# A change to a kernel

A Trainium2 kernel in raw Bass. Each change is traced through the code before it is run; then its result is given, and at the end why.

## The inputs

From the reference program:

~~~python
kernel_name = 'mk_prb_d2_jaxref_r8_0b889a'
~~~

The reference program's inputs, by name, type and shape:

~~~text
L0_attn_x: float32 [4, 512, 256]
L0_attn_Wz: float32 [256, 256]
L0_attn_bz: float32 [256]
L0_attn_Wn: float32 [256, 256]
L0_attn_bn: float32 [256]
L0_ffn_router_w: float32 [8, 256]
L0_ffn_gate_w: float32 [8, 256, 176]
L0_ffn_up_w: float32 [8, 256, 176]
L0_ffn_down_w: float32 [8, 176, 256]
L0_ffn_s_gate_w: float32 [256, 352]
L0_ffn_s_gate_b: float32 [352]
L0_ffn_s_up_w: float32 [256, 352]
L0_ffn_s_up_b: float32 [352]
L0_ffn_s_down_w: float32 [352, 256]
L0_ffn_s_down_b: float32 [256]
L1_attn_W_DKV_w: float32 [64, 256]
L1_attn_W_DKV_b: float32 [64]
L1_attn_W_UK_w: float32 [2048, 64]
L1_attn_W_UK_b: float32 [2048]
L1_attn_W_UV_w: float32 [2048, 64]
L1_attn_W_UV_b: float32 [2048]
L1_attn_W_KR_w: float32 [64, 128]
L1_attn_W_KR_b: float32 [64]
L1_attn_W_DQ_w: float32 [192, 256]
L1_attn_W_DQ_b: float32 [192]
L1_attn_W_UQ_w: float32 [2048, 192]
L1_attn_W_UQ_b: float32 [2048]
L1_attn_W_QR_w: float32 [64, 128]
L1_attn_W_QR_b: float32 [64]
L1_attn_W_O_w: float32 [256, 2048]
L1_attn_W_O_b: float32 [256]
L1_ffn_w_router: float32 [8, 256]
L1_ffn_wg: float32 [8, 640, 256]
L1_ffn_wu: float32 [8, 640, 256]
L1_ffn_wd: float32 [8, 256, 640]
L1_ffn_sg: float32 [2, 640, 256]
L1_ffn_su: float32 [2, 640, 256]
L1_ffn_sd: float32 [2, 256, 640]
~~~

## The kernel

This version passes the check below. Parts that the changes do not touch are left out, as marked.

~~~python
from contextlib import ExitStack
import concourse.bass as bass
from concourse import mybir
F32 = mybir.dt.float32
F32R = mybir.dt.float32r
I32 = mybir.dt.int32
U32 = mybir.dt.uint32
ALU = mybir.AluOpType
ACT = mybir.ActivationFunctionType
AX = mybir.AxisListType
P = 128
BATCH, SEQ, DIM = 4, 512, 256
TOKENS = BATCH * SEQ
NT = TOKENS // P
TPC = SEQ // P
KD = DIM // P
E = 8
TOPK = 2
# ... lines 19 to 36 left out
    def sb(self, name, shape, dt=F32):
        t = self.stack.enter_context(self.nc.sbuf_tensor(name, shape, dt))
        return t
# ... lines 40 to 107 left out
def norm_route_tensor(pe, G, n, ps):
# ... lines 109 to 127 left out
        last = pe.transpose(ps[:, 4, t * E:(t + 1) * E], n.logitsT[:, t * P:(t + 1) * P], G.ident[0:E, 0:E])
# ... lines 129 to 132 left out
    pe.matmul(ps[:, 6, 0:P], G.ones[:, :], flat, start=True, stop=True).then_inc(n.rank_done, 1)
    pe.wait_ge(n.ranks_read, 1)
def norm_route_scalar(act, G, n, ps, softmax):
    act.wait_ge(n.varp_ready, 1)
    act.activation(n.std[:, :], n.varp[:, :], ACT.Sqrt).then_inc(n.std_ready, 1)
    for g in range(PAIRS):
        act.wait_ge(n.tr_done, g + 1)
        act.activation(G.xT_hi[:, :, g * 256:(g + 1) * 256],
                       ps[:, g % 4, :].rearrange("p (k c) -> p k c", k=KD), ACT.Copy).then_inc(n.hi_done, 1)
    for i in range(BATCH):
        act.wait_ge(n.logitsT_done, i + 1)
        act.activation(n.logitsT[:, i * SEQ:(i + 1) * SEQ], ps[0:E, 4 + i, :], ACT.Copy).then_inc(n.logitsT_up, 1)
# ... lines 145 to 150 left out
def norm_route_vector(dve, G, n, ps, x, x_landed, softmax):
# ... lines 152 to 155 left out
    dve.tensor_tensor(n.rw_lo[:, :, :], n.rw[:, :, :], n.rw_hi[:, :, :], ALU.subtract).then_inc(n.rw_split, 1)
# ... lines 157 to 172 left out
    for t in range(NT):
        dve.tensor_scalar(n.xn[:, t, :], x[:, t, :], n.mv[:, t, 0:1], n.rstd[:, t:t + 1],
                          ALU.subtract, ALU.mult).then_inc(n.xn_ready, 1)
    for g in range(PAIRS):
        dve.wait_ge(n.tr_done, g + 1)
        dve.wait_ge(n.hi_done, g + 1)
        dve.tensor_tensor(G.xT_lo[:, :, g * 256:(g + 1) * 256], ps[:, g % 4, :].rearrange("p (k c) -> p k c", k=KD),
                          G.xT_hi[:, :, g * 256:(g + 1) * 256], ALU.subtract).then_inc(n.lo_done, 1)
    wide = [P, NT, E]
    def each(a):
        return a.unsqueeze(2).to_broadcast(wide)
    if softmax:
# ... lines 185 to 187 left out
        dve.tensor_tensor(n.probs[:, :, :], lg, each(n.rmax[:, :]), ALU.subtract).then_inc(n.rmax_ready, 1)
# ... lines 189 to 252 left out
        self.L, self.I, self.rows, self.n = L, hidden, rows, hidden // rows
# ... lines 254 to 285 left out
def rsync(sp, R, sorted_x, sorted_y, first):
    def load(i, k):
# ... lines 288 to 291 left out
        sp.dma_start(R.xg[:, k % 2, :], sorted_x[bass.ds(row, P), :]).then_inc(R.x_in[k % 2], 16)
    def store(i, k):
# ... lines 294 to 296 left out
        sp.dma_start(sorted_y[bass.ds(row, P), :], R.y[:, k % 2, :]).then_inc(R.y_stored[k % 2], 16)
# ... lines 298 to 310 left out
def rtensor(pe, G, R, W, ps, eid_ready, weights_landed):
    wide, down0 = 2 * R.I, KD * 2 * R.I
# ... lines 313 to 322 left out
    def gate_up(i, k):
        e = expert(i, k)
        at = pe.snap(e * R.stride)
# ... lines 326 to 343 left out
    def down(i, k):
        e = expert(i, k)
        at = pe.snap(e * R.stride)
# ... lines 347 to 349 left out
        for c in range(R.n):
            last = pe.matmul(ps[:, 7, 0:DIM], R.hT[:, k % 2, c * P:(c + 1) * P],
                             W[0:R.rows, bass.ds(at + (down0 + c * DIM), DIM)], start=(c == 0), stop=(c == R.n - 1))
# ... lines 353 to 371 left out
def rscalar(act, R, ps):
    gw = R.banks // 2 if R.banks > 1 else 1
    def x_up(i, k):
        act.wait_ge(R.x_tr, 2 * i + (k + 1))
        act.activation(R.xT[:, k % 2, :], ps[:, 4, 0:DIM], ACT.Copy).then_inc(R.x_up, 1)
# ... lines 377 to 382 left out
    def y_up(i, k):
# ... lines 384 to 386 left out
        act.activation(R.y[:, k % 2, :], ps[:, 7, 0:DIM], ACT.Copy).then_inc(R.y_up, 1)
# ... lines 388 to 401 left out
def rvector(dve, R, ps):
    gw = R.banks // 2 if R.banks > 1 else 1
    def h(i, k):
# ... lines 405 to 409 left out
        dve.tensor_tensor(dst, up, s, ALU.mult).then_inc(R.h_done, 1)
    def h_up(i, k):
        dve.wait_ge(R.h_tr, 2 * i + (k + 1))
        n = min(R.n, 4)
        if R.n > 4:
            dve.tensor_copy(R.hT[:, k % 2, 4 * P:R.n * P], ps[0:R.rows, 6, 0:(R.n - 4) * P])
        dve.tensor_copy(R.hT[:, k % 2, 0:n * P], ps[0:R.rows, 5, 0:n * P]).then_inc(R.h_up, 1)
# ... lines 417 to 422 left out
def gather_gpsimd(pool, G, R, sorted_y, first, second, gathered):
    for u in range(2):
        pool.wait_ge(R.y_stored[u], 16 * ((MAX_TILES + 1 - u) // 2))
    for t in range(NT):
        for r, dst in enumerate((first, second)):
            pool.indirect_dma_start(dst[:, t, :], None, sorted_y[:, :],
                                    bass.IndirectOffsetOnAxis(ap=G.slot[:, r, t:t + 1], axis=0)
                                    ).then_inc(gathered[t // TPC], 16)
def combine_vector(dve, G, acc, first, second, gathered, summed, added, g):
    dve.wait_ge(gathered[g], 16 * TOPK * TPC)
    dve.wait_ge(added, g + 2)
    for t in range(g * TPC, (g + 1) * TPC):
        dve.scalar_tensor_tensor(out=acc[:, t, :], in0=first[:, t, :], scalar=G.weight[:, 0, t:t + 1],
                                 in1=acc[:, t, :], op0=ALU.mult, op1=ALU.add).then_inc(summed, 1)
        dve.wait_ge(summed, 2 * t + 1)
        dve.scalar_tensor_tensor(out=acc[:, t, :], in0=second[:, t, :], scalar=G.weight[:, 1, t:t + 1],
                                 in1=acc[:, t, :], op0=ALU.mult, op1=ALU.add).then_inc(summed, 1)
class LoopChain:
    def __init__(self, engine, sem, i, per):
        self.engine, self.sem, self.i, self.per, self.k = engine, sem, i, per, 0
# ... lines 443 to 448 left out
def split_gpsimd(pool, raw, hi, lo, landed, steps, count):
# ... lines 450 to 453 left out
    pool.tensor_tensor(lo, raw, hi, ALU.subtract).then_inc(steps, 1)
    return count + 2
def make_constants(nc, c, G):
    G.ident = c.sb("ident", [P, P])
    G.tri = c.sb("tri", [P, P])
    G.upper = c.sb("upper", [P, P], F32R)
    G.ones = c.sb("ones", [P, P], F32R)
    G.fones = c.sb("fones", [P, NT])
    G.zeros = c.sb("zeros", [P, DIM])
    G.eiota_i = c.sb("eiota_i", [P, NT, E], I32)
    G.eiota = c.sb("eiota", [P, NT, E])
    G.mult_i = c.sb("mult_i", [P, NT], I32)
    G.mult128 = c.sb("mult128", [P, NT])
    G.tiota_i = c.sb("tiota_i", [1, MAX_TILES], I32)
    G.tiota = c.sb("tiota", [1, MAX_TILES])
    G.weight = c.sb("weight", [P, TOPK, NT])
    G.slot = c.sb("slot", [P, TOPK, NT], U32)
    G.eid = c.sb("eid", [1, MAX_TILES], I32)
    filled, made = c.sem("filled"), c.sem("made")
    with nc.Block() as block:
        @block.gpsimd
        def _(pool):
            pool.memset(G.ident[:, :], 0.0).then_inc(filled, 1)
            pool.memset(G.tri[:, :], 1.0).then_inc(filled, 1)
            pool.memset(G.ones[:, :].bitcast(F32), 1.0).then_inc(filled, 1)
# ... lines 479 to 484 left out
            pool.affine_select(out=G.ident[:, :], in_=G.ident[:, :], compare_op=ALU.not_equal, fill=1.0, base=0,
# ... lines 486 to 494 left out
def layer0(nc, G, ps, A, sorted_x, sorted_y, x_dram):
    with ExitStack() as stack:
        c = Ctx(nc, stack)
        hidden = c.sb("hidden", [P, (KD + len(S0)) * SEQ])
        h, hf = (hidden[:, a * SEQ:b * SEQ].rearrange("p (k c) -> p k c", k=b - a)
                 for a, b in ((0, KD), (KD, KD + len(S0))))
        n = NormRoute(c, 0, hidden[0:E, 0:TOKENS])
        R = Routed(c, 0, I0, C0, 1)
# ... lines 503 to 509 left out
        z, keep, s = (raw[:, i * KD * SEQ:(i + 1) * KD * SEQ].rearrange("p (k c) -> p k c", k=KD) for i in range(3))
# ... lines 511 to 514 left out
        sb = c.sb("sgu_b", [P, 2 * len(S0)])
        db, db_hi, db_lo = (c.sb(f"db_{s}", [1, DIM], d) for s, d in (("w", F32), ("hi", F32R), ("lo", F32R)))
        hs_hi, hs_lo = (c.sb(f"sh_{s}", [P, len(S0), SEQ], F32R) for s in ("hi", "lo"))
        x_landed = [c.sem(f"x_landed{i}") for i in range(BATCH)]
        (gw_in, gb_in, su_in, sd_in, sb_in, db_in, experts_in, zeroed, wsplit, gru_free, gru_mm, gates_done, gru_chain,
         gru_h, gate_done, up_done, silu_done, hf_done, hhi_done, hs_split, htr_done, down_done, bias_ready, summed) = (
            c.sem(f"{s}_0") for s in ("gw_in", "gb_in", "su_in", "sd_in", "sb_in", "db_in", "experts_in", "zeroed", "wsplit",
                              "gru_free", "gru_mm", "gates_done", "gru_chain", "gru_h", "gate_done", "up_done",
                              "silu_done", "hf_done", "hhi_done", "hs_split", "htr_done", "down_done", "bias_ready",
                              "summed"))
        gathered = [c.sem(f"gathered0_{g}") for g in range(BATCH)]
# ... lines 526 to 530 left out
        with nc.Block() as block:
            @block.sync
            def _(sp):
                for i in range(BATCH):
                    sp.dma_start(x[:, i * TPC:(i + 1) * TPC, :],
                                 x_dram[i * SEQ:(i + 1) * SEQ, :].rearrange("(t p) d -> p t d", p=P)
# ... lines 537 to 544 left out
                sp.dma_start(sorted_x.rearrange("(p a) d -> p a d", p=P),
                             G.zeros[:, :].unsqueeze(1).to_broadcast([P, MAX_TILES, DIM])).then_inc(zeroed, 16)
                sp.dma_start(W[:, :], A["e0"]).then_inc(experts_in, 16)
                rsync(sp, R, sorted_x, sorted_y, (n.scattered, 16 * TOPK * NT))
            @block.gpsimd
            def _(pool):
# ... lines 551 to 556 left out
                gather_gpsimd(pool, G, R, sorted_y, first, second, gathered)
            @block.tensor
            def _(pe):
                norm_route_tensor(pe, G, n, ps)
                pe.wait_ge(wsplit, 8)
                def sequence(i):
                    pe.wait_ge(gru_free, i + 1)
                    for m in range(4):
                        for k in range(KD):
                            w2 = [w[:, k, m * P:(m + 1) * P] for w in (gw_hi, gw_lo)]
                            x2 = [a[:, k, bass.ds(SEQ * i, SEQ)] for a in (G.xT_hi, G.xT_lo)]
# ... lines 568 to 571 left out
                    for ci, rows in enumerate(S0):
                        if ci == 2:
                            pe.wait_ge(hf_done, 3 * i + 1)
                        for part, bank, done in ((0, GATE[ci], gate_done), (SI0, UP[ci], up_done)):
                            for k in range(KD):
                                w2 = [w[:, k, part + ci * P:part + ci * P + rows] for w in (su_hi, su_lo)]
                                x2 = [a[:, k, bass.ds(SEQ * i, SEQ)] for a in (G.xT_hi, G.xT_lo)]
                                for q, (a, b) in enumerate(split_passes(w2, x2)):
                                    last = pe.matmul(ps[0:rows, bank, :], a, b, start=(k == 0 and q == 0),
                                                     stop=(k == KD - 1 and q == 2))
                            last.then_inc(done, 1)
                    pe.wait_ge(gru_h, 2 * i + 2)
                    pe.wait_ge(hf_done, 3 * i + 2)
                    for j in range(TPC):
                        for e in range(KD):
                            last = pe.transpose(ps[:, 4 + j // 2, (j % 2) * DIM + e * P:(j % 2) * DIM + (e + 1) * P],
                                                h[:, e, j * P:(j + 1) * P], G.ident[:, :])
                    last.then_inc(htr_done, 1)
                    pe.wait_ge(hs_split, 3 * i + 3)
                    for j in range(TPC):
                        out = ps[:, j // 2, (j % 2) * DIM:(j % 2 + 1) * DIM]
                        pe.matmul(out, G.ones[0:1, :], db_hi[:, :], start=True, stop=False)
                        pe.matmul(out, G.ones[0:1, :], db_lo[:, :], start=False, stop=False)
                        for ci, rows in enumerate(S0):
                            h2 = [a[0:rows, ci, j * P:(j + 1) * P] for a in (hs_hi, hs_lo)]
                            w2 = [w[0:rows, ci, :] for w in (sd_hi, sd_lo)]
# ... lines 598 to 609 left out
            def _(act):
# ... lines 611 to 613 left out
                def sequence(i):
                    for e in range(KD):
                        act.wait_ge(gru_mm, 4 * i + (e + 1))
                        act.activation(z[:, e, :], ps[:, e, :], ACT.Sigmoid, bias=gb[:, e:e + 1]
                                       ).then_inc(gates_done, 1)
                        act.activation(keep[:, e, :], ps[:, e, :], ACT.Sigmoid, bias=gbn[:, e:e + 1], scale=-1.0
                                       ).then_inc(gates_done, 1)
                    for e in range(KD):
                        act.wait_ge(gru_mm, 4 * i + (e + 3))
                        act.activation(s[:, e, :], ps[:, KD + e, :], ACT.Sigmoid, bias=gb[:, KD + e:KD + e + 1]
                                       ).then_inc(gates_done, 1)
                    def silu(ci):
                        rows = S0[ci]
                        act.wait_ge(gate_done, 3 * i + (ci + 1))
                        act.activation(hf[0:rows, ci, :], ps[0:rows, GATE[ci], :], ACT.Silu,
                                       bias=sb[0:rows, ci:ci + 1]).then_inc(silu_done, 1)
                    def round_h(ci):
                        rows = S0[ci]
                        act.wait_ge(hf_done, 3 * i + (ci + 1))
                        act.activation(hs_hi[0:rows, ci, :], hf[0:rows, ci, :], ACT.Copy).then_inc(hhi_done, 1)
# ... lines 634 to 645 left out
            def _(dve):
# ... lines 647 to 650 left out
                dve.tensor_scalar(gbn[:, :], gb[:, 0:2], -1.0, None, ALU.mult).then_inc(bias_ready, 1)
                dve.tensor_scalar(gb05[:, :], gb[:, 2:4], 0.5, None, ALU.add).then_inc(bias_ready, 1)
                dve.wait_ge(bias_ready, 2)
                def sequence(i):
                    link = LoopChain(dve, gru_chain, i, 5)
                    def gru(e):
# ... lines 657 to 659 left out
                        link(dve.tensor_tensor(z[:, e, :], z[:, e, :], s[:, e, :], ALU.mult))
                        dve.tensor_tensor_scan(h[:, e, :], keep[:, e, :], z[:, e, :], 0.5, ALU.mult,
                                               ALU.add).then_inc(gru_h, 1)
                    def shared(ci):
                        rows = S0[ci]
                        dve.wait_ge(up_done, 3 * i + (ci + 1))
                        dve.wait_ge(silu_done, 3 * i + (ci + 1))
                        dve.scalar_tensor_tensor(out=hf[0:rows, ci, :], in0=ps[0:rows, UP[ci], :],
                                                 scalar=sb[0:rows, 3 + ci:4 + ci], in1=hf[0:rows, ci, :],
                                                 op0=ALU.add, op1=ALU.mult).then_inc(hf_done, 1)
                    def rest(ci):
                        rows = S0[ci]
                        dve.wait_ge(hhi_done, 3 * i + (ci + 1))
                        dve.tensor_tensor(hs_lo[0:rows, ci, :], hf[0:rows, ci, :], hs_hi[0:rows, ci, :],
                                          ALU.subtract).then_inc(hs_split, 1)
# ... lines 675 to 683 left out
                    link(dve.tensor_tensor(acc_flat[:, bass.ds(CHUNK * i, CHUNK)], ps_flat[:, 4 * 512:6 * 512],
                                           x_flat[:, bass.ds(CHUNK * i, CHUNK)], ALU.add))
                    dve.wait_ge(down_done, i + 1)
                    dve.tensor_tensor(acc_flat[:, bass.ds(CHUNK * i, CHUNK)], ps_flat[:, 0:2 * 512],
                                      acc_flat[:, bass.ds(CHUNK * i, CHUNK)], ALU.add).then_inc(gru_free, 1)
# ... lines 689 to 693 left out
                combine_vector(dve, G, G.acc, first, second, gathered, summed, gru_free, 0)
                sequence(EARLY + 1)
                for g in range(1, BATCH):
                    combine_vector(dve, G, G.acc, first, second, gathered, summed, gru_free, g)
def layer1_shared(nc, G, ps, A, sorted_x):
    with ExitStack() as stack:
        c = Ctx(nc, stack)
        n = NormRoute(c, 1)
        NC = I1 // C1
        wide, down0, stride = 2 * I1, KD * 2 * I1, KD * 2 * I1 + NC * DIM
        raw = c.sb("s1_raw", [P, stride])
        w_hi, w_lo = c.sb("s1_hi", [P, stride], F32R), c.sb("s1_lo", [P, stride], F32R)
        hf = c.sb("s1_h", [P, 2, SEQ])
        hs_hi, hs_lo = c.sb("s1_hs_hi", [P, NC, SEQ], F32R), c.sb("s1_hs_lo", [P, NC, SEQ], F32R)
# ... lines 708 to 711 left out
        half = stride // 2
        with nc.Block() as block:
# ... lines 714 to 720 left out
            def _(pool):
                split_gpsimd(pool, raw[:, :], w_hi[:, :], w_lo[:, :], raw_in, wsplit, 0)
                scatter_gpsimd(pool, G, n, sorted_x)
                pool.wait_ge(n.scattered, 16 * TOPK * NT)
# ... lines 725 to 736 left out
            def _(pe):
                norm_route_tensor(pe, G, n, ps)
                for j in range(NSH):
                    pe.wait_ge(wsplit, 2 + 2 * j)
                    with pe.Fori(j * BATCH, (j + 1) * BATCH) as i:
                        for ci in range(NC):
                            pe.wait_ge(hf_done, NC * i + (ci + 1))
                            for part, bank, done in ((0, 2 * (ci % 2), gate_done), (I1, 2 * (ci % 2) + 1, up_done)):
                                for k in range(KD):
                                    at = k * wide + part + ci * P
                                    w2 = [w[:, at:at + P] for w in (w_hi, w_lo)]
                                    x2 = [a[:, k, bass.ds(SEQ * i - SEQ * BATCH * j, SEQ)]
# ... lines 749 to 752 left out
                                last.then_inc(done, 1)
# ... lines 754 to 759 left out
            def _(act):
                norm_route_scalar(act, G, n, ps, False)
                for j in range(NSH):
                    if j > 0:
                        act.wait_ge(down_done, j * BATCH)
                        act.wait_ge(raw_in, 16 * (j + 1))
                        act.activation(w_hi[:, 0:half], raw[:, 0:half], ACT.Copy).then_inc(round_done, 1)
                        act.activation(w_hi[:, half:stride], raw[:, half:stride], ACT.Copy).then_inc(round_done, 1)
                    with act.Fori(j * BATCH, (j + 1) * BATCH) as i:
# ... lines 769 to 773 left out
                        def round_h(ci):
                            act.wait_ge(hf_done, NC * i + (ci + 3))
                            act.activation(hs_hi[:, ci, :], hf[:, ci % 2, :], ACT.Copy).then_inc(hhi_done, 1)
# ... lines 777 to 783 left out
            def _(dve):
# ... lines 785 to 787 left out
                for j in range(NSH):
                    if j > 0:
                        dve.wait_ge(round_done, 1)
                        dve.tensor_tensor(w_lo[:, 0:half], raw[:, 0:half], w_hi[:, 0:half], ALU.subtract
                                          ).then_inc(wsplit, 1)
                        dve.wait_ge(round_done, 2)
                        dve.tensor_tensor(w_lo[:, half:stride], raw[:, half:stride], w_hi[:, half:stride],
                                          ALU.subtract).then_inc(wsplit, 1)
                    with dve.Fori(j * BATCH, (j + 1) * BATCH) as i:
                        def product(ci):
                            dve.wait_ge(up_done, NC * i + (ci + 1))
                            dve.wait_ge(silu_done, NC * i + (ci + 1))
                            dve.tensor_tensor(hf[:, ci % 2, :], ps[:, 2 * (ci % 2) + 1, :], hf[:, ci % 2, :], ALU.mult
                                              ).then_inc(hf_done, 1)
                        def rest(ci):
                            dve.wait_ge(hhi_done, NC * i + (ci + 1))
                            dve.tensor_tensor(hs_lo[:, ci, :], hf[:, ci % 2, :], hs_hi[:, ci, :], ALU.subtract
# ... lines 805 to 811 left out
                        tiles = G.acc[:, bass.ds(TPC * i - TPC * BATCH * j, TPC), :]
# ... lines 813 to 816 left out
        R = Routed(c, 1, I1, C1, 4)
# ... lines 818 to 838 left out
HEADS, HD = 16, 128
QC, KVC = 192, 64
QR = [96, 97]
HP = HEADS // 2
HALF = 2
SCALE = float(HD) ** -0.5
def attention(nc, G, ps, A, sorted_y, out_dram, stored):
    with ExitStack() as stack:
        c = Ctx(nc, stack)
        N_hi, N_lo = (c.sb(f"N_{s}", [QR[1], 2, HEADS * KVC], F32R) for s in ("hi", "lo"))
        U_hi, U_lo = (c.sb(f"U_{s}", [QR[1], 2, HEADS], F32R) for s in ("hi", "lo"))
        M = c.sb("M", [P, HP, DIM])
# ... lines 851 to 853 left out
        dk_hi, dk_lo = (c.sb(f"dk_{s}", [P, KD, 2 * KVC], F32R) for s in ("hi", "lo"))
        dq_b, dk_b = c.sb("dq_b", [QR[0], 2]), c.sb("dk_b", [P, 1])
        with ExitStack() as first:
            f = Ctx(nc, first)
            uq = f.sb("uq", [P, HEADS, QC + 1])
            uk = f.sb("uk", [P, HEADS, KVC + 1])
            uv = f.sb("uv", [P, HEADS, KVC])
            wo = f.sb("wo", [P, HEADS, DIM])
            uv_b, o_b = f.sb("uv_b", [P, HEADS]), f.sb("o_b", [1, DIM])
            dq, dk = f.sb("dq", [P, KD, QC]), f.sb("dk", [P, KD, 2 * KVC])
# ... lines 864 to 866 left out
        ckv = [c.sb(f"ckv_{s}", [P, TOKENS], F32R) for s in ("hi", "lo")]
        vall = c.sb("vall", [P, 2, NT, KVC], F32R)
# ... lines 869 to 871 left out
        G.U = (U_hi, U_lo)
        project_latents(nc, G, ps, cq, ckv, vall, v1, v0, qb, onesrow, obias, (dq_hi, dq_lo), (dk_hi, dk_lo), dq_b, dk_b)
        attend(nc, c, G, ps, sorted_y, out_dram, stored, (N_hi, N_lo), M, cq, ckv, vall, v1, v0, qb)
def absorb(nc, c, G, ps, A, N_hi, N_lo, U_hi, U_lo, M, obias, onesrow, dq_hi, dq_lo, dk_hi, dk_lo, dq_b, dk_b,
# ... lines 876 to 880 left out
    with nc.Block() as block:
# ... lines 882 to 895 left out
        def _(pool):
# ... lines 897 to 901 left out
            pool.tensor_tensor(dq_lo[:, :, :], dq[:, :, :], dq_hi[:, :, :], ALU.subtract).then_inc(dsplit, 1)
            pool.tensor_tensor(dk_lo[:, :, :], dk[:, :, :], dk_hi[:, :, :], ALU.subtract).then_inc(dsplit, 1)
            pool.wait_ge(dsplit, 2)
        @block.tensor
        def _(pe):
            pe.wait_ge(q_in, 32)
            for g in range(HEADS // GH):
                if g >= 2:
                    pe.wait_ge(n_lo, 2 * (g - 1))
                for ch in range(2):
                    rows, at = QR[ch], ch * QR[0]
                    for h in range(GH):
                        last = pe.matmul(ps[0:rows, 2 * (g % 2) + ch, h * (KVC + 1):(h + 1) * (KVC + 1)],
                                         uq[:, GH * g + h, at:at + rows], uk[:, GH * g + h, :], start=True, stop=True)
# ... lines 916 to 931 left out
        def _(act):
            for g in range(HEADS // GH):
                for ch in range(2):
                    act.wait_ge(n_mm, 2 * g + ch + 1)
                    src = ps[0:QR[ch], 2 * (g % 2) + ch, 0:GH * (KVC + 1)].rearrange("p (h c) -> p h c", h=GH)
                    dst = N_hi[0:QR[ch], ch, :].rearrange("p (h c) -> p h c", c=KVC)[:, GH * g:GH * (g + 1), :]
                    act.activation(dst, src[:, :, 0:KVC], ACT.Copy).then_inc(n_hi, 1)
                    act.activation(U_hi[0:QR[ch], ch, GH * g:GH * (g + 1)], src[:, :, KVC], ACT.Copy).then_inc(n_hi, 1)
        @block.vector
        def _(dve):
            for g in range(HEADS // GH):
                for ch in range(2):
                    dve.wait_ge(n_hi, 2 * (2 * g + ch + 1))
                    src = ps[0:QR[ch], 2 * (g % 2) + ch, 0:GH * (KVC + 1)].rearrange("p (h c) -> p h c", h=GH)
                    hi = N_hi[0:QR[ch], ch, :].rearrange("p (h c) -> p h c", c=KVC)[:, GH * g:GH * (g + 1), :]
                    lo = N_lo[0:QR[ch], ch, :].rearrange("p (h c) -> p h c", c=KVC)[:, GH * g:GH * (g + 1), :]
                    dve.tensor_tensor(U_lo[0:QR[ch], ch, GH * g:GH * (g + 1)], src[:, :, KVC],
                                      U_hi[0:QR[ch], ch, GH * g:GH * (g + 1)], ALU.subtract)
                    dve.tensor_tensor(lo, src[:, :, 0:KVC], hi, ALU.subtract).then_inc(n_lo, 1)
            for p in range(HP):
                dve.wait_ge(m_mm, p + 1)
                for r in range(2):
                    a, b = r * KVC, (r + 1) * KVC
# ... lines 955 to 959 left out
def project_latents(nc, G, ps, cq, ckv, vall, v1, v0, qb, onesrow, obias, dq, dk, dq_b, dk_b):
    with ExitStack() as stack:
        c = Ctx(nc, stack)
        (ob_mm, ob_up, ob_add, ckv_mm, cq_mm, ckv_hi, ckv_lo, cq_hi, cq_lo, ones_set, tr_mm, vall_hi, vall_lo, qbT_mm,
         qbT_up, qb_mm, qb_up) = (c.sem(f"{s}_pl") for s in (
             "ob_mm", "ob_up", "ob_add", "ckv_mm", "cq_mm", "ckv_hi", "ckv_lo", "cq_hi", "cq_lo", "ones_set", "tr_mm",
             "vall_hi", "vall_lo", "qbT_mm", "qbT_up", "qb_mm", "qb_up"))
        obias_all = c.sb("obias_all", [P, DIM])
        qbT = c.sb("qbT", [HEADS, 2, SEQ])
        def span(b):
            return slice(b * SEQ, (b + 1) * SEQ)
        with nc.Block() as block:
            @block.tensor
            def _(pe):
                def qb_transposes(a):
                    pe.wait_ge(qbT_up, a + 1)
                    for t in range(TPC):
                        last = pe.transpose(ps[:, 4 * (a % 2) + 1, t * HEADS:(t + 1) * HEADS],
                                            qbT[:, a % 2, t * P:(t + 1) * P], G.ident[0:HEADS, 0:HEADS])
                    last.then_inc(qb_mm, 1)
                pe.matmul(ps[:, 4, 0:DIM], onesrow[:, :], obias[:, :], start=True, stop=True).then_inc(ob_mm, 1)
                for b in range(BATCH + 1):
                    if b < BATCH:
# ... lines 983 to 990 left out
                        for w, cols, out, done in ((dk, slice(0, P), ps[:, bank + 2, :], ckv_mm),
                                                   (dq, slice(0, QR[0]), ps[0:QR[0], bank, :], cq_mm),
                                                   (dq, slice(QR[0], QC), ps[0:QR[0], bank + 1, :], cq_mm)):
# ... lines 994 to 998 left out
                            last.then_inc(done, 1)
                    if b >= 1:
                        a, bank = b - 1, 4 * ((b - 1) % 2)
                        pe.wait_ge(ckv_lo, a + 1)
                        for part in range(2):
                            for t in range(TPC):
                                last = pe.transpose(ps[:, bank + 3 - part, t * P:(t + 1) * P],
                                                    ckv[part][:, a * SEQ + t * P:a * SEQ + (t + 1) * P].bitcast(F32),
                                                    G.ident[:, :])
                            last.then_inc(tr_mm, 1)
                        pe.wait_ge(cq_lo, 2 * a + 2)
                        pe.wait_ge(ones_set, 2 * a + 4)
# ... lines 1011 to 1020 left out
            def _(act):
                act.wait_ge(ob_mm, 1)
                act.activation(obias_all[:, :], ps[:, 4, 0:DIM], ACT.Copy).then_inc(ob_up, 1)
                for b in range(BATCH + 1):
                    if b < BATCH:
                        bank = 4 * (b % 2)
                        act.wait_ge(ckv_mm, b + 1)
                        act.activation(ckv[0][:, span(b)], ps[:, bank + 2, :], ACT.Identity, bias=dk_b[:, 0:1]
                                       ).then_inc(ckv_hi, 1)
                        act.wait_ge(cq_mm, 2 * b + 2)
                        for m in range(2):
                            act.activation(cq[0][0:QR[0], m, span(b)], ps[0:QR[0], bank + m, :], ACT.Identity,
                                           bias=dq_b[:, m:m + 1]).then_inc(cq_hi, 1)
                    if b >= 1:
                        a, bank = b - 1, 4 * ((b - 1) % 2)
                        act.wait_ge(tr_mm, 2 * a + 1)
                        act.activation(vall[:, 0, a * TPC:(a + 1) * TPC, :],
                                       ps[:, bank + 3, :].rearrange("p (t c) -> p t c", t=TPC)[:, :, 0:KVC], ACT.Copy
                                       ).then_inc(vall_hi, 1)
                        act.wait_ge(qbT_mm, a + 1)
                        act.activation(qbT[:, a % 2, :], ps[0:HEADS, bank, :], ACT.Copy).then_inc(qbT_up, 1)
            @block.vector
            def _(dve):
# ... lines 1044 to 1048 left out
                for b in range(BATCH + 1):
                    if b >= 2:
                        qb_copy(b - 2)
                    if b < BATCH:
                        bank = 4 * (b % 2)
                        dve.wait_ge(ckv_hi, b + 1)
                        dve.scalar_tensor_tensor(out=ckv[1][:, span(b)], in0=ps[:, bank + 2, :], scalar=dk_b[:, 0:1],
                                                 in1=ckv[0][:, span(b)], op0=ALU.add, op1=ALU.subtract
                                                 ).then_inc(ckv_lo, 1)
                        for m in range(2):
                            dve.wait_ge(cq_hi, 2 * b + (m + 1))
                            dve.scalar_tensor_tensor(out=cq[1][0:QR[0], m, span(b)], in0=ps[0:QR[0], bank + m, :],
                                                     scalar=dq_b[:, m:m + 1], in1=cq[0][0:QR[0], m, span(b)],
                                                     op0=ALU.add, op1=ALU.subtract).then_inc(cq_lo, 1)
                    if b >= 1:
                        a, bank = b - 1, 4 * ((b - 1) % 2)
                        dve.wait_ge(tr_mm, 2 * a + 2)
                        dve.tensor_copy(vall[:, 1, a * TPC:(a + 1) * TPC, :],
                                        ps[:, bank + 2, :].rearrange("p (t c) -> p t c", t=TPC)[:, :, 0:KVC]
                                        ).then_inc(vall_lo, 1)
                qb_copy(BATCH - 1)
            @block.gpsimd
            def _(pool):
                for i, (part, value) in enumerate(((v1[:, :, KVC:P], 1.0), (v0[:, :, KVC:P], 0.0))):
                    pool.memset(part.bitcast(F32), value).then_inc(ones_set, 1)
                    pool.wait_ge(ones_set, i + 1)
                pool.wait_ge(ob_up, 1)
                for b in range(BATCH):
                    pool.wait_ge(cq_mm, 2 * b + 2)
                    for part in range(2):
                        pool.memset(cq[part][QR[0]:QR[1], 1, span(b)].bitcast(F32), 1.0 - part).then_inc(ones_set, 1)
                        pool.wait_ge(ones_set, 2 * b + (part + 3))
                    tiles = G.acc[:, b * TPC:(b + 1) * TPC, :]
                    pool.tensor_tensor(tiles, tiles, obias_all[:, :].unsqueeze(1).to_broadcast([P, TPC, DIM]), ALU.add
                                       ).then_inc(ob_add, 1)
                    pool.wait_ge(ob_add, b + 1)
def attend(nc, c, G, ps, sorted_y, out_dram, stored, N, M, cq, ckv, vall, v1, v0, qb):
# ... lines 1086 to 1104 stand in the diff
    ROUTED = TOPK * TPC
    def heads(b, h):
        return HEADS * b + h
    def sequences(engine, step, tail):
        for s in range(LEAD):
            step(0, s, False)
        with engine.Fori(0, BATCH - 1) as b:
            for s in range(LEAD, HEADS + LEAD):
                step(b, s, False)
        for s in range(LEAD, HEADS + 1):
            step(BATCH - 1, s, True)
        tail(BATCH - 1)
    def begins(b):
        return isinstance(b, int) and b == 0
    def normalised(s):
        return ((s - 3) // 2, 0) if s % 2 else ((s - 4) // 2, 1)
    def nothing(b):
        pass
    with nc.Block() as block:
        @block.sync
        def _(sp):
            for b in range(BATCH):
                sp.wait_ge(oadd, 2 * b + 2)
                sp.dma_start(out_dram.rearrange("(t p) d -> p t d", p=P)[:, b * TPC:(b + 1) * TPC, :],
                             G.acc[:, b * TPC:(b + 1) * TPC, :]).then_inc(stored, 16)
            sp.wait_ge(stored, 16 * BATCH)
# ... lines 1131 to 1140 stand in the diff
                cols = slice(half * HC, (half + 1) * HC)
                pool.tensor_tensor(O[:, p % HP, cols], num[:, p % 2, cols], den[:, p % 2, cols], ALU.mult
                                   ).then_inc(normed, 1)
            def step(b, s, last):
                k = s % HEADS
                if k == 0 and s < HEADS or s == HEADS and not last:
                    here = b + s // HEADS
                    if s == HEADS:
                        pool.wait_ge(summed, ROUTED * b + ROUTED)
# ... lines 1150 to 1162 stand in the diff
                    normalise(b, s)
                if not (last and s >= HEADS):
                    pool.wait_ge(exps, 4 * HEADS * b + (4 * s + 4))
                    for i in range(2):
                        cols = slice(i * SEQ, (i + 1) * SEQ)
                        pool.tensor_tensor(p_lo[:, 1, cols], pf[:, 1, cols], p_hi[:, 1, cols], ALU.subtract
                                           ).then_inc(lo_b, 1)
                if s == HEADS + 3:
                    pool.wait_ge(op_mm, 2 * b + 2)
# ... lines 1172 to 1177 stand in the diff
        def _(pe):
            def q_proj(b, p, first=False):
                if not first:
                    pe.wait_ge(q_lo, heads(b, 2 * p))
                    if p == HP + 3:
                        pe.wait_ge(oadd, 2 * b + 2)
                here = b + p // HP
                for ch in range(2):
                    at = 2 * (p % HP) * KVC
                    n2 = [w[0:QR[ch], ch, at:at + 2 * KVC] for w in N]
                    c2 = [w[0:QR[ch], ch, bass.ds(SEQ * here, SEQ)] for w in cq]
                    for q, (u, v) in enumerate(split_passes(n2, c2)):
                        done = pe.matmul(ps[:, QB, :], u, v, start=(ch == 0 and q == 0), stop=(ch == 1 and q == 2))
                done.then_inc(qp_mm, 1)
            def maxima(b, h, half, first=False):
                if half == 0:
                    pe.wait_ge(q_lo, heads(b, h + 1))
                if not first:
                    pe.wait_ge(mx_done, 2 * HEADS * b + (2 * h + half))
                for i in range(2):
                    t = 2 * half + i
                    done = pe.matmul(ps[:, i, :], qs[:, h % 4, t * P:(t + 1) * P],
                                     ckv[0][:, bass.ds(SEQ * (b + h // HEADS), SEQ)], start=True, stop=True)
# ... lines 1201 to 1218 stand in the diff
                    if not first:
                        pe.wait_ge(drained, 2 * HEADS * b + 2 * h)
                    if h % HEADS == 0:
                        pe.wait_ge(v1_up, b + (h // HEADS + 1))
                        pe.wait_ge(v0_up, b + (h // HEADS + 1))
                    pe.wait_ge(lo_a, heads(b, h + 1))
                for i in range(HALF):
                    if half == 1:
                        pe.wait_ge(lo_b, 2 * HEADS * b + (2 * h + i + 1))
                    t, cols = HALF * half + i, slice(i * SEQ, (i + 1) * SEQ)
                    for q, (u, v) in enumerate(((v1, p_hi), (v1, p_lo), (v0, p_hi))):
                        done = pe.matmul(ps[:, PVB, :], u[:, t, :], v[:, half, cols],
                                         start=(t == 0 and q == 0), stop=(t == TPC - 1 and q == 2))
                if half == 1:
                    done.then_inc(pv_mm, 1)
            def output(b, half, last=False):
                pe.wait_ge(normed, 2 * HP * b + (2 * (HP - 1) + half + 1))
                pe.wait_ge(q_lo, heads(b, HEADS) if last else heads(b, HEADS + 6))
                if half == 1:
                    pe.wait_ge(oadd, 2 * b + 1)
                for i in range(2):
                    t = 2 * half + i
                    for p in range(HP):
                        done = pe.matmul(ps[:, QB, i * DIM:(i + 1) * DIM], O[:, p, t * P:(t + 1) * P], M[:, p, :],
                                         start=(p == 0), stop=(p == HP - 1))
                done.then_inc(op_mm, 1)
            def step(b, s, last):
                here, more, first = not (last and s >= HEADS), not (last and s + 1 >= HEADS), begins(b) and s == 0
                if more:
                    maxima(b, s + 1, 0)
                if not first:
                    values(b, s - 1, 0, begins(b) and s == 1)
                if here:
                    scores(b, s, 0, first)
                if more:
                    maxima(b, s + 1, 1)
                if not first:
                    values(b, s - 1, 1)
                if s == HEADS + 3:
                    output(b, 1)
                if here:
                    scores(b, s, 1, first)
                if s == HEADS + 2:
                    output(b, 0)
                if s % 2 == 1 and not (last and (s + 3) // 2 >= HP):
                    q_proj(b, (s + 3) // 2)
            def tail(b):
                output(b, 0, True)
                output(b, 1, True)
            q_proj(0, 0, True)
            q_proj(0, 1)
            maxima(0, 0, 0, True)
            maxima(0, 0, 1)
            sequences(pe, step, tail)
        @block.scalar
        def _(act):
            def q_up(b, p):
                act.wait_ge(qp_mm, HP * b + (p + 1))
# ... lines 1277 to 1282 stand in the diff
            def fix_values(here):
                act.activation(v1[:, :, 0:KVC], vall[:, 0, bass.ds(TPC * here, TPC), :].bitcast(F32), ACT.Copy
                               ).then_inc(v1_up, 1)
            def exponentials(b, s, half):
                src = ps[:, 2 + 2 * half:4 + 2 * half, :].rearrange("p b c -> p (b c)")
                if not (begins(b) and s == 0):
                    if half == 0:
                        act.wait_ge(lo_a, heads(b, s))
                    else:
                        act.wait_ge(lo_b, 2 * HEADS * b + 2 * s)
                act.activation(pf[:, half, :], src, ACT.Exp, scale=SCALE).then_inc(exps, 1)
                act.activation(p_hi[:, half, :], src, ACT.Exp, scale=SCALE).then_inc(exps, 1)
            def drain(b, h):
                p, at = h // 2, (h % 2) * KVC
                act.wait_ge(pv_mm, heads(b, h + 1))
                if h % 2 == 0 and not (begins(b) and p < 2):
                    act.wait_ge(normed, 2 * HP * b + 2 * (p - 1))
                act.activation(num[at:at + KVC, p % 2, :], ps[0:KVC, PVB, :], ACT.Copy).then_inc(drained, 1)
                act.activation(den[at:at + KVC, p % 2, :], ps[KVC:P, PVB, :], ACT.Copy).then_inc(drained, 1)
            def step(b, s, last):
                here = not (last and s >= HEADS)
                if here:
                    act.wait_ge(st_mm, 2 * HEADS * b + (2 * s + 1))
                    exponentials(b, s, 0)
                if not (begins(b) and s == 0):
                    drain(b, s - 1)
                if s == HEADS and not last:
                    fix_values(b + 1)
                if here:
                    act.wait_ge(st_mm, 2 * HEADS * b + (2 * s + 2))
                    if s == HEADS - 1 and not last:
                        fix_keys(b + 1)
                    exponentials(b, s, 1)
                if s % 2 == 1 and not (last and (s + 3) // 2 >= HP):
                    q_up(b, (s + 3) // 2)
            q_up(0, 0)
            q_up(0, 1)
            fix_keys(0)
            fix_values(0)
            sequences(act, step, nothing)
        @block.vector
        def _(dve):
            def q_rest(b, p):
                for r in range(2):
                    h = 2 * p + r
                    dve.wait_ge(q_hi, heads(b, h + 1))
# ... lines 1329 to 1335 stand in the diff
                dve.wait_ge(mx_mm, 2 * HEADS * b + (2 * h + half + 1))
                dve.tensor_reduce(mx[:, 2 * half:2 * half + 2], ps[:, 0:2, :], AX.X, ALU.max).then_inc(mx_done, 1)
            def row_shift(b, h):
                bias = qb[:, bass.ds(TPC * (b + h // HEADS), TPC), h % HEADS]
                dve.wait_ge(mx_done, 2 * HEADS * b + (2 * h + 2))
                dve.tensor_tensor(full[:, :], mx[:, :], bias, ALU.add).then_inc(full_done, 1)
                dve.wait_ge(full_done, heads(b, h + 1))
                dve.tensor_tensor(shift[:, h % 2, :], bias, full[:, :], ALU.subtract).then_inc(shift_done, 1)
            def invert(b, s):
                p, half = normalised(s)
                dve.wait_ge(drained, 2 * HEADS * b + 4 * (p + 1))
                part = den[:, p % 2, half * HC:(half + 1) * HC]
                dve.reciprocal(part, part).then_inc(inverted, 1)
            def add_output(b, half):
                dve.wait_ge(op_mm, 2 * b + (half + 1))
                dve.wait_ge(summed, ROUTED * b + ROUTED)
                tiles = G.acc[:, bass.ds(TPC * b + 2 * half, 2), :].rearrange("p t d -> p (t d)")
                dve.tensor_tensor(tiles, ps[:, QB, :], tiles, ALU.add).then_inc(oadd, 1)
            def add_routed(b, k):
                r, j = k % TOPK, k // TOPK
                tile = G.acc[:, bass.ds(TPC * b + j, 1), :].rearrange("p a d -> p (a d)")
                dve.wait_ge(gathered, 16 * ROUTED * b + 16 * ROUTED)
                if r > 0:
                    dve.wait_ge(summed, ROUTED * b + k)
                dve.scalar_tensor_tensor(out=tile, in0=rows[:, r, j, :], scalar=wfix[:, r, j:j + 1], in1=tile,
                                         op0=ALU.mult, op1=ALU.add).then_inc(summed, 1)
            def step(b, s, last):
                here, more = not (last and s >= HEADS), not (last and s + 1 >= HEADS)
                if more:
                    row_max(b, s + 1, 0)
                if s == HEADS + 3:
                    add_output(b, 0)
                if s % 2 == 0 and s > 0 and not (last and (s + 2) // 2 >= HP):
                    q_rest(b, (s + 2) // 2)
                if s >= 3 and s % 2 == 1:
                    invert(b, s)
                if more:
                    row_max(b, s + 1, 1)
                    row_shift(b, s + 1)
                if s == HEADS and not last:
                    dve.wait_ge(pv_mm, heads(b, HEADS))
                    fix_values(b + 1)
                if here:
                    dve.wait_ge(exps, 4 * HEADS * b + (4 * s + 2))
                    dve.tensor_tensor(p_lo[:, 0, :], pf[:, 0, :], p_hi[:, 0, :], ALU.subtract).then_inc(lo_a, 1)
                if s >= 3 and s % 2 == 0:
                    invert(b, s)
                if s == HEADS - 1 and not last:
                    dve.wait_ge(st_mm, 2 * HEADS * b + 2 * HEADS)
# ... lines 1385 to 1387 left out
                if ROUTED <= s < 2 * ROUTED:
                    add_routed(b, s - ROUTED)
# ... lines 1390 to 1412 left out
        G.acc = c.sb("acc", [P, NT, DIM])
        G.xT_hi = c.sb("xT_hi", [P, KD, TOKENS], F32R)
        G.xT_lo = c.sb("xT_lo", [P, KD, TOKENS], F32R)
# ... lines 1416 to 1424 left out
def kernel(**inputs):
# ... lines 1426 to 1429 left out
    def rows(w, p=P):
# ... lines 1431 to 1435 left out
    def padded(w):
        out = np.zeros((-(-w.shape[0] // P) * P, w.shape[1]), w.dtype)
        out[:w.shape[0]] = w
        return rows(out)
# ... lines 1440 to 1447 left out
    host = {
        "L0_router": rows(a["L0_ffn_router_w"].T),
        "gru_w": rows(np.concatenate([a["L0_attn_Wz"].T, a["L0_attn_Wn"].T], 1)),
        "gru_b": np.concatenate([cols(a["L0_attn_bz"]), cols(a["L0_attn_bn"])], 1),
        "s0_gu": rows(np.concatenate([a["L0_ffn_s_gate_w"], a["L0_ffn_s_up_w"]], 1)),
# ... lines 1453 to 1458 left out
    host.update({
        "L1_router": rows(a["L1_ffn_w_router"].T),
# ... lines 1461 to 1465 left out
        "uk": bias_column(a["L1_attn_W_UK_w"], a["L1_attn_W_UK_b"], KVC).transpose(1, 0, 2),
        "uv": a["L1_attn_W_UV_w"].reshape(HEADS, HD, KVC).transpose(1, 0, 2),
        "wo": a["L1_attn_W_O_w"].reshape(DIM, HEADS, HD).transpose(2, 1, 0),
        "dq": rows(a["L1_attn_W_DQ_w"].T),
        "dk": rows(np.concatenate([a["L1_attn_W_DKV_w"].T] * 2, 1)),
# ... lines 1471 to 1485 left out
    return r.results[0]["out"].reshape(BATCH, SEQ, DIM)
~~~

## The check

Each version is built for the chip and then run in the instruction-level simulator with its race detector on. The run must end, and the outputs must be finite and agree with the reference within bounds. A version can fail by a data race, a semaphore race, a deadlock, NaN or inf, wrong values, a read of memory that it has not written, or a refusal by the build. The simulator fills memory that was never written with NaN and refuses most reads of bytes that still belong to an earlier tile. The race detector takes semaphore waits and drains, with what follows from them, as order. Queue order serves between TensorE's matmuls and transposes, except in the row-tile case below; on another engine it does not order a compute instruction's write after an earlier compute instruction's read, whatever the distance. It also counts as data races, when nothing orders them, two engines on one PSUM bank and 32-partition quadrant, reads included; two matmuls from different row tiles of one tiling mode into one bank and quadrant; and two Pool instructions in which different Q7 cores both read or both write the same 16 partitions, the cores being counted from each operand's start partition. A wait on an engine's compute instruction covers its earlier compute instructions. Most reads of SBUF or PSUM bytes last written under another tensor's name are refused, padding included.

## Change 1, to the kernel above

~~~diff
--- before.py
+++ after.py
@@ -1086,19 +1086,20 @@
     ckc = [c.sb(f"ckc_{s}", [P, SEQ], F32R) for s in ("hi", "lo")]
     qs = c.sb("qs", [P, 4, SEQ], F32R)
     mx, full, shift = c.sb("mx", [P, TPC]), c.sb("full", [P, TPC]), c.sb("shift", [P, 2, TPC])
-    diag = c.sb("diag", [P, 2, TPC, P], F32R)
+    q2 = c.sb("q2", [P, 4, SEQ], F32R)
     pf = c.sb("pf", [P, 2, HALF * SEQ])
     p_hi, p_lo = c.sb("p_hi", [P, 2, HALF * SEQ], F32R), c.sb("p_lo", [P, 2, HALF * SEQ], F32R)
     num, den = c.sb("num", [P, 2, SEQ]), c.sb("den", [P, 2, SEQ])
     O = c.sb("O", [P, HP, SEQ])
     index, wfix = c.sb("index", [P, TOPK, TPC], U32), c.sb("wfix", [P, TOPK, TPC])
     rows = c.sb("rows", [P, TOPK, TPC, DIM])
-    (ckc_hi, ckc_lo, v1_up, v0_up, qp_mm, q_hi, q_lo, mx_mm, mx_done, full_done, shift_done, diag_done, st_mm,
-     exps, lo_a, lo_b, pv_mm, drained, inverted, normed, op_mm, oadd, fixed, gathered, summed) = (
+    (ckc_hi, ckc_lo, v1_up, v0_up, qp_mm, q_hi, q_twice, q_lo, mx_mm, mx_done, full_done, shift_done, diag_done, st_mm,
+     exps, lo_a, lo_b, pv_mm, drained, inverted, normed, op_mm, oadd, ones_set, fixed, gathered,
+     summed) = (
          c.sem(f"{s}_at") for s in (
-             "ckc_hi", "ckc_lo", "v1_up", "v0_up", "qp_mm", "q_hi", "q_lo", "mx_mm", "mx_done", "full_done",
+             "ckc_hi", "ckc_lo", "v1_up", "v0_up", "qp_mm", "q_hi", "q_twice", "q_lo", "mx_mm", "mx_done", "full_done",
              "shift_done", "diag_done", "st_mm", "exps", "lo_a", "lo_b", "pv_mm", "drained", "inverted", "normed",
-             "op_mm", "oadd", "fixed", "gathered", "summed"))
+             "op_mm", "oadd", "ones_set", "fixed", "gathered", "summed"))
     QB, PVB = 6, 7
     LEAD = 4
     HC = SEQ // 2
@@ -1131,10 +1132,16 @@
         @block.gpsimd
         def _(pool):
             def make_diag(b, h):
+                if h >= 2:
+                    pool.wait_ge(lo_b, 2 * HEADS * b + 2 * (h - 1))
                 pool.wait_ge(shift_done, heads(b, h + 1))
-                pool.tensor_tensor(diag[:, h % 2, :, :], G.ident[:, :].unsqueeze(1).to_broadcast([P, TPC, P]),
-                                   shift[:, h % 2, :].unsqueeze(2).to_broadcast([P, TPC, P]), ALU.mult
-                                   ).then_inc(diag_done, 1)
+                for half in range(2):
+                    rows, wide = slice(half * KVC, (half + 1) * KVC), [KVC, TPC, KVC]
+                    out = q2[KVC:P, h % 4, :].rearrange("p (t c) -> p t c", t=TPC)[:, :, half * KVC:(half + 1) * KVC]
+                    pool.tensor_tensor(out, G.ident[rows, rows].unsqueeze(1).to_broadcast(wide),
+                                       shift[rows, h % 2, :].unsqueeze(2).to_broadcast(wide), ALU.mult
+                                       ).then_inc(diag_done, 1)
+                    pool.wait_ge(diag_done, 2 * HEADS * b + (2 * h + half + 1))
             def normalise(b, s):
                 p, half = normalised(s)
                 pool.wait_ge(inverted, 2 * HP * b + (2 * p + half + 1))
@@ -1150,13 +1157,15 @@
                     pool.tensor_copy(index[:, :, :], G.slot[:, :, bass.ds(TPC * here, TPC)]).then_inc(fixed, 1)
                     pool.tensor_copy(wfix[:, :, :], G.weight[:, :, bass.ds(TPC * here, TPC)]).then_inc(fixed, 1)
                     pool.wait_ge(fixed, 2 * here + 2)
-                if not (last and s + 1 >= HEADS):
-                    make_diag(b, s + 1)
-                if k < ROUTED and not (last and s >= HEADS):
-                    r, j = k % TOPK, k // TOPK
+                for g in {0: (), 1: (0, 1)}.get(k, (k,)):
+                    if g >= ROUTED or last and s >= HEADS:
+                        continue
+                    r, j = g % TOPK, g // TOPK
                     pool.indirect_dma_start(rows[:, r, j, :], None, sorted_y[:, :],
                                             bass.IndirectOffsetOnAxis(ap=index[:, r, j:j + 1], axis=0)
                                             ).then_inc(gathered, 16)
+                if not (last and s + 1 >= HEADS):
+                    make_diag(b, s + 1)
                 if s == HEADS + 3:
                     pool.wait_ge(op_mm, 2 * b + 1)
                 if s >= 3:
@@ -1172,6 +1181,8 @@
             def tail(b):
                 normalise(b, HEADS + 1)
                 normalise(b, HEADS + 2)
+            pool.memset(ckc[1][KVC:P, :].bitcast(F32), 1.0).then_inc(ones_set, 1)
+            pool.wait_ge(ones_set, 1)
             make_diag(0, 0)
             sequences(pool, step, tail)
         @block.tensor
@@ -1201,18 +1212,19 @@
                 done.then_inc(mx_mm, 1)
             def scores(b, h, half, first=False):
                 if half == 0:
-                    pe.wait_ge(diag_done, heads(b, h + 1))
+                    pe.wait_ge(diag_done, 2 * HEADS * b + (2 * h + 2))
+                    pe.wait_ge(q_twice, heads(b, h + 1))
                     if h % HEADS == 0:
                         pe.wait_ge(ckc_hi, b + (h // HEADS + 1))
                         pe.wait_ge(ckc_lo, b + (h // HEADS + 1))
+                        if begins(b) and h == 0:
+                            pe.wait_ge(ones_set, 1)
                 if not first:
                     pe.wait_ge(exps, 4 * HEADS * b + (4 * (h - 1) + 2 * half + 2))
                 for i in range(HALF):
                     t, out = HALF * half + i, ps[:, 2 + 2 * half + i, :]
                     pe.matmul(out, ckc[0][:, t * P:(t + 1) * P], qs[:, h % 4, :], start=True, stop=False)
-                    pe.matmul(out, ckc[1][:, t * P:(t + 1) * P], qs[:, h % 4, :], start=False, stop=False)
-                    done = pe.matmul(out, G.ones[:, :], diag[:, h % 2, :, :].rearrange("p t c -> p (t c)"),
-                                     start=False, stop=True)
+                    done = pe.matmul(out, ckc[1][:, t * P:(t + 1) * P], q2[:, h % 4, :], start=False, stop=True)
                 done.then_inc(st_mm, 1)
             def values(b, h, half, first=False):
                 if half == 0:
@@ -1277,6 +1289,10 @@
                 for r in range(2):
                     act.activation(qs[0:KVC, (2 * p + r) % 4, :], ps[r * KVC:(r + 1) * KVC, QB, :],
                                    ACT.Copy).then_inc(q_hi, 1)
+                act.wait_ge(q_hi, heads(b, 2 * p + 2))
+                at = 2 * p % 4
+                act.activation(q2[0:KVC, at:at + 2, :], qs[0:KVC, at:at + 2, :].bitcast(F32), ACT.Copy
+                               ).then_inc(q_twice, 2)
             def fix_keys(here):
                 act.activation(ckc[0][:, :], ckv[0][:, bass.ds(SEQ * here, SEQ)].bitcast(F32), ACT.Copy
                                ).then_inc(ckc_hi, 1)
@@ -1329,7 +1345,7 @@
                     dve.tensor_tensor(qs[KVC:P, h % 4, :], ps[r * KVC:(r + 1) * KVC, QB, :],
                                       qs[0:KVC, h % 4, :], ALU.subtract).then_inc(q_lo, 1)
             def fix_keys(here):
-                dve.tensor_copy(ckc[1][:, :], ckv[1][:, bass.ds(SEQ * here, SEQ)]).then_inc(ckc_lo, 1)
+                dve.tensor_copy(ckc[1][0:KVC, :], ckv[1][0:KVC, bass.ds(SEQ * here, SEQ)]).then_inc(ckc_lo, 1)
             def fix_values(here):
                 dve.tensor_copy(v0[:, :, 0:KVC], vall[:, 1, bass.ds(TPC * here, TPC), :]).then_inc(v0_up, 1)
             def row_max(b, h, half):
~~~

### Trace

1. The hunks in order.
- Allocation: `diag` goes, `q2` [P, 4, SEQ] F32R comes; semaphores `q_twice`, `ones_set` are added.
- `make_diag` (Pool): a wait on `lo_b`; two half writes into `q2[KVC:P, h % 4]`, each incrementing `diag_done` and waiting on it.
- Pool `step`: gathers regrouped by `k` and moved before `make_diag`.
- Pool prologue: memset of `ckc[1][KVC:P, :]` to 1.0, `ones_set`.
- `scores` (PE): `diag_done` count doubled, waits on `q_twice` and `ones_set`; three matmuls become two, the second `ckc[1]` against `q2`.
- `q_up` (ACT): a wait on `q_hi`, a copy `qs[0:KVC]` to `q2[0:KVC]`, `q_twice` += 2.
- `fix_keys` (DVE): writes only `ckc[1][0:KVC]`.

2. Space. `diag` took 2·4·128·4 = 4096 bytes per partition, `q2` takes 4·512·4 = 8192. Growth is 4 KiB; several allocations are left out, so the total cannot be formed.

3. Is the arithmetic kept? `dk` is the DKV weight doubled (`[...] * 2`), so `ckc[0]` holds k_hi on both partition halves, and `qs` holds q_hi on 0:64, q_lo on 64:128. The first matmul gives k_hi·(q_hi + q_lo). The new second gives k_lo·q_hi from rows 0:64 plus the column sums of `q2[64:128]` through the ones. In half 0, column t·128 + c receives `ident[r, c] * shift[r, t]`, summing to `shift[c, t]`; in half 1, column t·128 + 64 + c receives `shift[64 + c, t]`. Each query column gets its own shift. Only k_lo·q_lo is dropped, a second-order term. The values hold.

4. Who writes the new bytes before the first read? `q2[0:64]` slots 0 to 3 come from `q_up(0, 0)` and `q_up(0, 1)`; `q2[64:128, 0]` from both halves of `make_diag(0, 0)`, covering all 512 columns; `ckc[1][64:128]` from the memset. `scores(0, 0, 0)` waits `diag_done >= 2`, `q_twice >= 1`, `ckc_lo >= 1`, `ones_set >= 1`. The memset precedes `make_diag(0, 0)` with a Pool wait between, and nothing rewrites those rows afterwards. No unwritten byte is read.

5. `diag_done` counts. `make_diag(b, h)` leaves 32b + 2h + 2: (0, 0) gives 2, (0, 1) gives 4, (1, 5) gives 44, (3, 15) gives 128. `scores` waits `2 * HEADS * b + (2 * h + 2)`: 2, 4, 44, 128. They agree.

6. `q_twice` counts. `q_up(b, p)` adds 2, reaching 16b + 2p + 2. `scores(b, h)` waits 16b + h + 1: for h = 0 value 1, h = 1 value 2, h = 2 value 3, h = 3 value 4. For even h the value is never held exactly; the semaphore steps 0, 2, 4. Can different increments meet the wait? All come from ScalarE in one sequence, and value 1 is first passed by the increment of `q_up(0, 0)` alone, value 3 by that of `q_up(0, 1)`. One increment meets each wait. The Trainium skill's overview says compute semaphores increment by 1; whether the builder rejects 2 is not visible here, so this stays a build risk, not a finding.

7. The ACT copy reads `qs[0:64]`, just written by ACT: `act.wait_ge(q_hi, heads(b, 2 * p + 2))` is the count after both copies, so that read is ordered. DVE `q_rest` only reads these rows and writes 64:128. When `q_up(b, p + 2)` rewrites the slot, is the earlier ACT read finished? It waits `qp_mm` for p + 2; that `q_proj` at s = 2p + 1 follows `scores(b, 2p + 1)`, which waited on `q_twice` for pair p. Ordered.

8. Is `q2[0:64]` overwritten while PE reads it? `q_up(b, p)` at s = 2p − 3 overwrites heads 2p − 4 and 2p − 3. In the PE step, `scores(b, s, 1)` stands before `q_proj(b, (s + 3) // 2)`, and the Trainium skill's "PSUM — Partial Sum Buffer" states that matmuls start and complete in program order. So `qp_mm` covers those reads. For p = 2, s = 1: heads 0 and 1, both scored.

9. Is `q2[64:128, h % 4]` overwritten early? Its last reader is `scores(h − 4)`. The wait `lo_b >= 32b + 2(h − 1)` means the Pool subtractions through step h − 2 have completed; these waited `exps >= 4s + 4`, which followed `st_mm` for `scores(h − 2, 1)`. For h = 4: `lo_b >= 6`, steps 0 to 2, covering `scores(0)`. For h = 17, b = 0: `lo_b >= 32`, steps 0 to 15. The values are produced earlier on the same queue, so no cycle forms.

10. Pool cores. The check counts cores from each operand's start partition. Half 0 reads `ident` and `shift` on 0:64 with cores 0 to 3 and writes 64:128 with cores 0 to 3. Half 1 reads and writes 64:128 with cores 0 to 3. Full-height Pool instructions use cores 4 to 7 for 64:128. Half 0 and half 1 are separated, and followed, by `pool.wait_ge(diag_done, ...)`, so later Pool instructions are ordered after them.

11. Earlier neighbours of `make_diag(b, s + 1)`. The `p_lo` subtractions of step s − 1 bring `lo_b` to 32b + 2s; the new wait with h = s + 1 is 32b + 2s exactly. A wait on an engine's compute instruction covers its earlier compute instructions, so `normalise` of step s − 1 is covered too. For h = 0 the `ones_set` wait precedes; for h = 1 the previous Pool work is `make_diag(0, 0)` and the `fixed` copies, both waited. At s = 16 the copies are followed by `wait_ge(fixed, ...)`.

12. The gathers now stand before `make_diag`. At k = 1: g = 0, 1; k = 2 to 7: g = k; k = 0 and k ≥ 8: none. That is 8 per sequence, 128 on `gathered`, matching `16 * ROUTED * b + 16 * ROUTED`. Could a gather's read of `index` count against half 1 as a core conflict? They are DMAs reading `index`, and `make_diag` touches `ident`, `shift`, `q2` only; the Trainium skill does not say how a detector counts them. The rows overwrite at s = 17 follows `wait_ge(summed, ROUTED * b + ROUTED)` at s = 16. The rewrite of `index` at s = 16 follows the same wait, which follows `gathered`. In the last sequence, s = 16 has k = 0 and issues none.

13. `shift[:, h % 2]` is rewritten by DVE `row_shift(h + 2)` after `mx_done`, from `maxima(h + 2, 1)` in PE step h + 1, which follows `scores(h + 1, 0)` waiting `diag_done` for h + 1. That covers Pool's reads for h.

14. Legality. The Pool operands are SBUF; in each half both inputs start on the same partition (0, then 64), while half 0 writes from partition 64. The local name `rows` in `make_diag` does not leak into `step`. The F32R destination from Pool matches the old `diag`, with start partitions 0 and 64 on quadrant edges. `fix_keys` keeps its waits and writes a subset.

15. Weighing. No count mismatch, unwritten read or unordered write was found. The riskiest new access is the Pool write into `q2[KVC:P]` from shifted cores, closed before by `pool.wait_ge(lo_b, 2 * HEADS * b + 2 * (h - 1))` and after by the `diag_done` wait. The remaining risks are a build refusal (space, the increment of 2, the partition shift on Pool) and a core-conflict report. The forecast is a pass.

Verdict before the run: it passes the check (chance of passing: 66 in 100).

### Result

The version failed with a data race.

~~~text
RaceCondition: Serialization hazard (Pool instruction with Q7 core 4 reading SBUF partitions 64-79 then Pool instruction with Q7 core 0 reading SBUF partitions 64-79): the earlier instruction completes at semaphore $157 >= 32 and engine Pool has only waited for $157 >= 0 when the current instruction issues; two Q7 cores both reading, or both writing, the same 16 SBUF partitions at the same time can corrupt data and hang the Pool engine (seen on trn2 hardware). Make the Pool engine wait for the earlier instruction's completion before it issues the current one.
Earlier instruction:
I-4799 :  PL DMACopy out=[dt.float32@rows_set+1024:[[2048, 128], [1, 256]]] in=[dt.float32@sorted_y_set:[[256, 4992], [1, 256]], dt.uint32@index_set+4:[[8, 128], [1, 1]], R[Pool_last_index_4797]] queue=qPoolDynamic mode=Copy oob_is_err=True cce_op=AluOpType.bypass single_packet=False ant_dge_precooked=False  update:S[gathered_at]+=16
Current instruction:
I-4804 :  PL TensorTensor wait:S[diag_done_at]>=5 out=[dt.float32r@q2_set+132160:[[2048, 64], [128, 4], [1, 64]]] in=[dt.float32@ident_set+8256:[[128, 64], [0, 4], [1, 64]], dt.float32@shift_set+512:[[8, 64], [1, 4], [0, 64]]] op=AluOpType.mult  update:S[diag_done_at]++1
~~~

## Trying a fix

The message pairs two Pool instructions: I-4799, the gather for g = 1 (`index_set+4`, r = 1, j = 0), whose core 4 reads partitions 64-79, and I-4804, half 1 of `make_diag`, whose operands start at partition 64, so core 0 reads them. At k = 1 gathers 0 and 1 raise `gathered` to 32; Pool has waited for 0. Its waits on `lo_b`, `shift_done` and `diag_done` count no gather. Step 12 set this aside because the tensors differ, but the hazard goes by cores and partitions. The half starting at `KVC` set it off. Moving the gathers back would leave them outstanding at the next `make_diag`. A repair can wait for every gather's full count before that call. In the gather loop one line serves all k, both sides of `HEADS` included.

~~~diff
--- before.py
+++ after.py
@@ -1165,4 +1165,5 @@
                                             bass.IndirectOffsetOnAxis(ap=index[:, r, j:j + 1], axis=0)
                                             ).then_inc(gathered, 16)
+                    pool.wait_ge(gathered, 16 * ROUTED * b + 16 * (ROUTED * (s // HEADS) + g + 1))
                 if not (last and s + 1 >= HEADS):
                     make_diag(b, s + 1)
~~~

Each gather is complete before `make_diag` starts, so no core-4 read is open beside half 1. The counts are exact: (0, 1) waits 16 then 32, (0, 7) waits 128, (0, 17) waits 144 then 160, (3, 7) waits 512. A gather's completion depends on no later Pool work, so no cycle forms. Later increments follow each wait. The main risk is a second fault, such as one around `q2` or `q_twice`, that this stop hid. Chance of passing: 84 in 100.

The patched version passed the check.

The run confirms that waiting for every gather removes the reported conflict, and that no second fault appears in the check; the patched version was not run on a chip. It cures the fault: no gather's core-4 read is open when half 1 issues. Pool now does no later work of a step while that step's gathers are in flight. At k = 1 the wait after g = 0 adds order beyond need; one wait for both gathers would serve. Nor must the wait stand before the whole call: it is enough before half 1, since half 0 reads partitions 0 to 63 from the same cores as a gather, and in the failing run half 0 issued beside the open gathers without a report.

## Why change 1 failed

The check's rule decides: two Pool instructions may not, unordered, both read or both write the same 16 partitions from different Q7 cores, counted from each operand's start partition. The tensor does not matter, and an indirect DMA issued from Pool counts through its index read. Before the change the full-height `make_diag` gave partitions 64-79 to the same core as the gathers, so a gather in flight beside it was no conflict. The message says that this can corrupt data and hang the Pool engine, as seen on trn2.

The trace in hindsight. Step 12 asked the right question and closed it wrongly: "They are DMAs reading `index`, and `make_diag` touches `ident`, `shift`, `q2` only". It took a shared tensor as the condition for a conflict.

Step 10 already held the numbers: half 1 reads 64:128 with cores 0 to 3, full-height instructions with cores 4 to 7. `index[:, r, j:j + 1]` is full height, and in the failing version no `pool.wait_ge(gathered, ...)` stands between a gather and the `make_diag` call of its step; the patched version has one, inside the loop.

Step 11 omitted the gathers, the nearest earlier neighbours at k = 1 to 7. A gather completes on its own semaphore, so a wait on Pool's compute instructions does not cover it. Step 15 therefore named the wrong access: the `q2` write, while the fault lay in half 1's reads from partition 64, which no wait ordered after the gathers. The semaphore counts in steps 5, 6 and 9 recount correctly.

To carry over. When a change moves the start partition of a Pool operand, or adds or moves a Pool instruction beside operands that start at other partitions, list every Pool-queue instruction that may still be in flight, indirect DMAs and their index reads included. Compare cores per 16 partitions, reads with reads and writes with writes, regardless of tensor. Each mismatch needs a Pool wait or an explicit Pool drain that covers the earlier instruction's completion.
